# A change to a kernel

A Trainium2 kernel in raw Bass. Each change is traced through the code before it is run; then its result is given, and at the end why.

## The inputs

From the reference program:

~~~python
kernel_name = 'mk_adj_ffn_d1_adj_r2_9a0968'
~~~

The reference program's inputs, by name, type and shape:

~~~text
x: float32 [512, 128]
adj: int32 [512, 512]
L0_gnn_h_neigh: float32 [512, 128]
L0_gnn_Wq: float32 [128, 128]
L0_gnn_bq: float32 [128]
L0_gnn_Wk: float32 [128, 128]
L0_gnn_bk: float32 [128]
L0_gnn_Wv: float32 [128, 128]
L0_gnn_bv: float32 [128]
L0_gnn_Wo: float32 [128, 128]
L0_gnn_bo: float32 [128]
L0_gnn_E: float32 [2, 128]
L0_ffn_w1s: float32 [255, 128]
L0_ffn_b1s: float32 [255]
L0_ffn_w2s: float32 [255, 128, 128]
L0_ffn_b2s: float32 [255, 128]
~~~

## The kernel

This version passes the check below. Parts that the changes do not touch are left out, as marked.

~~~python
from contextlib import ExitStack
import concourse.bass as bass
from concourse import mybir
F32 = mybir.dt.float32
I32 = mybir.dt.int32
F16 = mybir.dt.float16
BF16 = mybir.dt.bfloat16
AX_X = mybir.AxisListType.X
ALU = mybir.AluOpType
ACT = mybir.ActivationFunctionType
P = 128
N_TOK = 512
N_NEIGH = 512
D = 128
HEADS = 8
DH = D // HEADS
TILES = N_TOK // P
NT = N_NEIGH // P
UNITS = TILES * HEADS
DEPTH = 7
LEVELS = DEPTH + 1
NODES = 2 ** LEVELS - 1
NODES_PAD = 2 ** LEVELS
LEAVES = 2 ** DEPTH
LEAF0 = LEAVES - 1
EPS = 1e-5
MASKED = 1e9
SCALE = float(DH) ** -0.5
RING = 4
W2_PARTS = 4
HALF = 4
STEP = 2 * HALF
BY_DVE = (2, 3)
BY_ACT = STEP - sum(BY_DVE)
SUMS = STEP
SUMMED_AFTER = ((), (0, 1), (2,), (3,))
STORED_AFTER = ((), (), (0, 1), (2, 3))
LAG = 2
PARTS = 3
PAIRS = ((0, 0), (0, 1), (0, 2), (1, 0), (1, 1), (2, 0))
STACK = len(PAIRS) * DH
K_RUNS = ((0, 3, 0, 1), (3, 2, 0, 1), (5, 1, 0, 1))
Q_RUNS = ((0, 1, 0, 3), (3, 1, 1, 2), (5, 1, 2, 1))
Q_SLICES = ((0, P), (P, N_TOK))
TILE_SLICES = tuple((lo // P, hi // P) for lo, hi in Q_SLICES)
GROUPS = ((0, 2), (2, 4))
BIASES = 2 * D + NODES
BV, BO, B1 = 0, D, 2 * D
def list_entries(nc, engine, nodes, at):
    at = nc.s_assert_within(at, 0, TILES * NODES_PAD - STEP,
                            skip_runtime_bounds_check_because="at is a multiple of STEP inside the lists")
    _, found = nc.values_load_multi_w_load_instructions(
        nodes[0:1, bass.ds(at, STEP)], engines=(engine,), min_val=0, max_val=NODES,
        skip_runtime_bounds_check_because="entries are node numbers, NODES past the list's end")
    return found
def list_lengths(nc, engine, entries):
    _, lengths = nc.values_load_multi_w_load_instructions(
        entries[0:1, 0:TILES], engines=(engine,), min_val=STEP, max_val=NODES_PAD)
    return lengths
# ... lines 60 to 67 left out
def gnn_ffn_kernel(nc, x, adj, neigh_t, w_t, cols, rows, w1_t, w2_t, b2, k_parts, q_parts, x1_rows, out):
    with ExitStack() as ctx:
        def sb(name, shape, dt=F32):
            return ctx.enter_context(nc.sbuf_tensor(name, shape, dt))
        def ps(name):
            return ctx.enter_context(nc.psum_tensor(name, [P, 512], F32))
        def sem(name):
            return ctx.enter_context(nc.semaphore(name))
        def view(tensor, lo, size, dt, pattern, **dims):
            return tensor.rearrange("p a n -> p (a n)").bitcast(dt)[:, lo:lo + size].rearrange(pattern, **dims)
        w2 = sb("w2", [P, NODES_PAD, D])
        x_sb = sb("x_sb", [P, TILES, D])
        mask = sb("mask", [P, TILES, N_NEIGH], BF16)
        msg = sb("msg", [P, N_NEIGH])
        w_sb = sb("w_sb", [P, 4, D])
        col_sb = sb("col_sb", [P, 4])
        row_sb = sb("row_sb", [P, BIASES])
# ... lines 85 to 88 left out
        before = sb("before", [P, P], F16)
# ... lines 90 to 100 left out
        h_sb, o_sb = (row_pair[:, i, :].rearrange("p (t d) -> p t d", d=D) for i in range(2))
        h_t = sb("h_t", [P, N_TOK])
        early = sb("early", [P, 2 * HEADS + PARTS, N_NEIGH], BF16)
        k_st = early[:, 0:HEADS, :]
        q_st = early[:, HEADS:2 * HEADS, :]
        k_p = early[:, 2 * HEADS:, :]
        q_p = sb("q_p", [P, PARTS, N_TOK], BF16)
        v_st = sb("v_st", [P, NT, HEADS, PARTS, DH], BF16)
        prob = sb("prob", [P, RING, N_NEIGH])
# ... lines 110 to 113 left out
        o_t = sb("o_t", [P, N_TOK])
        x1 = sb("x1", [P, TILES, D])
        sides = sb("sides", [P, TILES, LEAVES, 2], F16)
# ... lines 117 to 133 left out
        adj_sb = prob[:].bitcast(I32)
        k_f, q_f, v_f = o_t[:], x1[:].rearrange("p t d -> p (t d)"), o_sb[:].rearrange("p t d -> p (t d)")
# ... lines 136 to 141 left out
        h_p = view(q_p[:], 0, TILES * 2 * D, F16, "p (t i d) -> p t i d", i=2, d=D)
# ... lines 143 to 146 left out
        s_ps = ctx.enter_context(nc.psum_tensor("s_ps", [P, 4, 512], F32))
        score_ps = [s_ps[:, i, :] for i in range(2)]
        o_ps = [s_ps[:, 2 + i, 0:HEADS * PARTS * DH] for i in range(2)]
        turn_ps = [ps(f"turn_ps{i}") for i in range(2)]
        aux_ps = ps("aux_ps")
        misc_ps = ps("misc_ps")
        product_ps = [[s_ps[:, j, 0:D] for j in range(HALF)],
                      [b[:, 0:D] for b in (turn_ps[0], turn_ps[1], aux_ps, misc_ps)]]
        x_in, adj_in, w_in, neigh_in = sem("x_in"), sem("adj_in"), sem("w_in"), sem("neigh_in")
        col_in, row_in, b2_zero, b2_in, w1_in = (
            sem("col_in"), sem("row_in"), sem("b2_zero"), sem("b2_in"), sem("w1_in"))
        w2_in = [sem(f"w2_in{i}") for i in range(W2_PARTS)]
        consts, consts2, msg_ready, mask_ready = sem("consts"), sem("consts2"), sem("msg_ready"), sem("mask_ready")
        veps_ready, rstd_ready, h_ready, ht_ready = (
            sem("veps_ready"), sem("rstd_ready"), sem("h_ready"), sem("ht_ready"))
        x_biased, k_split, v_split = sem("x_biased"), sem("k_split"), sem("v_split")
        q_split, q_done, q_out, q_stacked = (
            [sem(f"{what}{i}") for i in range(len(Q_SLICES))] for what in ("q_split", "q_done", "q_out", "q_stacked"))
        k_done, h_turned, v_done = sem("k_done"), sem("h_turned"), sem("v_done")
        k_out, k_stacked = sem("k_out"), sem("k_stacked")
        scored, masked, exped, turned, hi_moved, lo_moved, summed = (
            sem("scored"), sem("masked"), sem("exped"), sem("turned"), sem("hi_moved"), sem("lo_moved"),
            sem("summed"))
# ... lines 170 to 193 left out
        def stack(eng, dst, src, runs, stacked, lo=0, hi=512):
            parts = src.rearrange("i (c h) n -> (i c) h n", h=HEADS)
            for r, n, i, times in runs:
                rows = parts[i * DH:(i + n) * DH, :, lo:hi]
                if times > 1:
                    rows = rows.unsqueeze(0).to_broadcast([times, n * DH, HEADS, hi - lo])
                eng.dma_start(dst[r * DH:(r + n * times) * DH, :, lo:hi], rows).then_inc(stacked, 16)
        def by_act(half):
            first = (HALF - BY_DVE[0]) * half
            return [(first + j - BY_DVE[half], j) for j in range(BY_DVE[half], HALF)]
        @block.sync
        def _(sp):
            sp.dma_start(msg[:], neigh_t).then_inc(neigh_in, 16)
            sp.dma_start(x_sb[:], x.rearrange("(t p) d -> p t d", p=P)).then_inc(x_in, 16)
            sp.dma_start(adj_sb, adj.rearrange("(t p) n -> p t n", p=P)).then_inc(adj_in, 16)
            sp.wait_ge(k_split, 2 * PARTS)
            sp.dma_start(k_parts.rearrange("i p n -> p i n"), k_p[:]).then_inc(k_out, 16)
            for i, (lo, hi) in enumerate(Q_SLICES):
                sp.wait_ge(q_split[i], 2 * PARTS)
                sp.dma_start(q_parts.rearrange("i p n -> p i n")[:, :, lo:hi], q_p[:, :, lo:hi]).then_inc(q_out[i], 16)
                if i == 0:
                    sp.wait_ge(k_out, 16)
                    stack(sp, k_st, k_parts, K_RUNS, k_stacked)
                sp.wait_ge(q_out[i], 16)
                stack(sp, q_st, q_parts, Q_RUNS, q_stacked[i], lo, hi)
            sp.wait_ge(k_stacked, 16 * len(K_RUNS))
            sp.wait_ge(b2_zero, 1)
            sp.dma_start(b2_sb[:, 0, :], b2[0:P, :]).then_inc(b2_in, 16)
            sp.dma_start(b2_sb[0:NODES - P, 1, :], b2[P:NODES, :]).then_inc(b2_in, 16)
            per = NODES_PAD // W2_PARTS
            for i in range(W2_PARTS):
                n0, n1 = i * per, min((i + 1) * per, NODES)
                sp.dma_start(w2[:, n0:n1, :], w2_t[:, n0 * D:n1 * D].rearrange("p (n o) -> p n o", o=D)
                             ).then_inc(w2_in[i], 16)
        @block.gpsimd
        def _(pool):
            nc.gpsimd.memset(ident[:], 0.0).then_inc(consts, 1)
            nc.gpsimd.memset(mhalf[:], -0.5).then_inc(consts, 1)
            pool.wait_ge(consts, 1)
            nc.gpsimd.affine_select(out=ident[:], in_=ident[:], compare_op=ALU.not_equal, fill=1.0,
                                    base=0, pattern=[[-1, P]], channel_multiplier=1).then_inc(consts, 1)
            nc.gpsimd.memset(b2_sb[:], 0.0).then_inc(b2_zero, 1)
            nc.gpsimd.memset(zero_col[:], 0.0).then_inc(zero_ready, 1)
            pool.wait_ge(consts, 3)
            for i, (t0, t1) in enumerate(TILE_SLICES):
                pool.wait_ge(veps_ready, i + 1)
                nc.gpsimd.tensor_tensor(rstd[:, t0:t1], veps[:, t0:t1], mhalf[:, t0:t1], ALU.pow
                                        ).then_inc(rstd_ready, 1)
            pool.wait_ge(row_in, 16)
            pool.wait_ge(h_ready, 2)
            nc.gpsimd.tensor_tensor(x_sb[:], x_sb[:], row_sb[:, BO:BO + D].unsqueeze(1).to_broadcast([P, TILES, D]),
                                    ALU.add).then_inc(x_biased, 1)
            for i in range(PARTS - 1):
                pool.wait_ge(v_split, 2 * i + 2)
                nc.gpsimd.tensor_tensor(v_f.rearrange("p (a c) -> p a c", c=DH),
                                        v_f.rearrange("p (a c) -> p a c", c=DH),
                                        v_st[:, :, :, i, :].rearrange("p m h c -> p (m h) c"),
                                        ALU.subtract).then_inc(v_split, 1)
            nc.gpsimd.memset(ones_h[:], 1.0).then_inc(consts2, 1)
            nc.gpsimd.memset(w2[:, NODES:NODES_PAD, :], 0.0).then_inc(consts2, 1)
            nc.gpsimd.memset(path[:], 0.0).then_inc(consts2, 1)
            nc.gpsimd.memset(before[:], 1.0).then_inc(consts2, 1)
            pool.wait_ge(consts2, 4)
            nc.gpsimd.memset(path[:, :, 0:1], 1.0).then_inc(consts2, 1)
            nc.gpsimd.affine_select(out=before[:], in_=before[:], compare_op=ALU.is_gt, fill=0.0,
# ... lines 259 to 295 left out
            tile_turns(nc, pool, list_lengths(nc, pool.engine, entries), nodes, add_scaled, store)
            pool.wait_ge(stored, 16 * TILES)
        @block.scalar
        def _(act):
            act.dma_start(col_sb[:], cols).then_inc(col_in, 16)
            act.dma_start(w_sb[:], w_t.rearrange("p (m o) -> p m o", m=4)).then_inc(w_in, 16)
            act.preload_act_table(ACT.Exp)
            act.dma_start(row_sb[:], rows.to_broadcast([P, BIASES])).then_inc(row_in, 16)
            act.dma_start(w1_sb[:], w1_t).then_inc(w1_in, 16)
            act.wait_ge(k_done, 1)
            nc.scalar.activation(k_f, aux_ps[:], ACT.Identity, bias=col_sb[:, 1:2]).then_inc(k_split, 1)
            for i in range(PARTS):
                act.wait_ge(k_split, 2 * i + 1)
                nc.scalar.activation(k_p[:, i, :], k_f, ACT.Copy).then_inc(k_split, 1)
            for i in range(PARTS):
                act.wait_ge(v_split, 2 * i + 1)
                nc.scalar.activation(v_st[:, :, :, i, :].rearrange("p m h c -> p (m h) c"),
                                     v_f.rearrange("p (a c) -> p a c", c=DH), ACT.Copy).then_inc(v_split, 1)
            for u in range(UNITS + LAG):
                if u >= LAG:
# ... lines 316 to 320 left out
                if u < UNITS:
                    t, h = divmod(u, HEADS)
                    act.wait_ge(masked, u + 1)
                    nc.scalar.activation(prob[:, u % RING, :], prob[:, u % RING, :], ACT.Exp,
                                         bias=negmax[:, t, h:h + 1], scale=-1.0,
                                         accum_out=psums[:, t, h:h + 1]).then_inc(exped, 1)
            act.preload_act_table(ACT.Gelu)
# ... lines 328 to 337 left out
            act.wait_ge(zero_ready, 1)
            act.wait_ge(summed, UNITS)
            act.wait_ge(lo_moved, UNITS)
            for i in range(len(Q_SLICES)):
                act.wait_ge(q_stacked[i], 16 * len(Q_RUNS))
            act.wait_ge(k_out, 16)
# ... lines 344 to 382 left out
        def _(pe):
            def keep_busy(n):
                for _ in range(n):
                    nc.tensor.matmul(s_ps[:, 3, :], ones_h[:], count_row[:], start=True, stop=True)
            def transposes(bank, src, done, t0=0, t1=TILES):
                for t in range(t0, t1):
                    last = nc.tensor.transpose(bank[:, t * P:(t + 1) * P], src[:, t, :], ident[:])
                last.then_inc(done, 1)
            pe.wait_ge(consts, 3)
            pe.wait_ge(w_in, 16)
            pe.wait_ge(msg_ready, 1)
            nc.tensor.matmul(aux_ps[:], w_sb[:, 1, :], msg[:], start=True, stop=True).then_inc(k_done, 1)
            for i, ((lo, hi), (t0, t1)) in enumerate(zip(Q_SLICES, TILE_SLICES)):
                pe.wait_ge(h_ready, i + 1)
                transposes(turn_ps[i], h_sb, h_turned, t0, t1)
                if i == 1:
                    for m in range(NT):
                        last = nc.tensor.matmul(turn_ps[0][:, m * D:(m + 1) * D], msg[:, m * P:(m + 1) * P],
                                                w_sb[:, 2, :], start=True, stop=True)
                    last.then_inc(v_done, 1)
                    pe.wait_ge(k_split, 1)
                pe.wait_ge(ht_ready, i + 1)
                nc.tensor.matmul((misc_ps, aux_ps)[i][:, 0:hi - lo], w_sb[:, 0, :], h_t[:, lo:hi],
                                 start=True, stop=True).then_inc(q_done[i], 1)
            def scores(u):
                t, h = divmod(u, HEADS)
                if u >= 2:
                    pe.wait_ge(masked, u - 1)
                if u == HEADS:
                    pe.wait_ge(q_stacked[1], 16 * len(Q_RUNS))
                nc.tensor.matmul(score_ps[u % 2], q_st[0:STACK, h, t * P:(t + 1) * P], k_st[0:STACK, h, :],
                                 start=True, stop=True).then_inc(scored, 1)
            def weighted_values(u):
                t, h = divmod(u, HEADS)
                pe.wait_ge(lo_moved, u + 1)
                if h == 0 and t >= 2:
                    pe.wait_ge(o_moved, t - 1)
                for i in range(2):
                    for m in range(NT):
                        last = nc.tensor.matmul(o_ps[t % 2][:, h * PARTS * DH:(h + 1) * PARTS * DH],
                                                prob_t[:, u % 2, i, m * P:(m + 1) * P],
                                                v_st[:, m, h].rearrange("p i c -> p (i c)"),
                                                start=(i == 0 and m == 0), stop=(i == 1 and m == NT - 1))
                last.then_inc(summed, 1)
            pe.wait_ge(k_stacked, 16 * len(K_RUNS))
            pe.wait_ge(q_stacked[0], 16 * len(Q_RUNS))
            scores(0)
            scores(1)
            for u in range(UNITS):
                if u + 2 < UNITS:
                    scores(u + 2)
# ... lines 434 to 436 left out
                if u == 0:
                    pe.wait_ge(v_split, 1)
                if u == 1:
                    pe.wait_ge(ht_ready, 2)
# ... lines 441 to 444 left out
                if u == LAG:
                    pe.wait_ge(v_split, 2 * PARTS)
                if u >= LAG:
                    weighted_values(u - LAG)
            for u in range(UNITS - LAG, UNITS):
# ... lines 450 to 457 left out
            for i, (t0, t1) in enumerate(GROUPS):
                pe.wait_ge(ot_ready, i + 1)
                for t in range(t0, t1):
                    last = nc.tensor.matmul((misc_ps, aux_ps)[i][:, t * D:(t + 1) * D], o_t[:, t * P:(t + 1) * P],
                                            w_sb[:, 3, :], start=True, stop=True)
# ... lines 463 to 576 left out
        def _(dve):
# ... lines 578 to 590 left out
            def normalise(src, nth, t0=0, t1=TILES):
                dve.wait_ge(rstd_ready, nth)
                for t in range(t0, t1):
                    ins = nc.vector.tensor_scalar(h_sb[:, t, :], src[:, t, :], mv[:, t, 0:1],
                                                  rstd[:, t:t + 1], ALU.subtract, ALU.mult)
                ins.then_inc(h_ready, 1)
            def split(src, parts, done, at=0):
                for i in range(len(parts)):
                    nc.vector.tensor_copy(parts[i], src).then_inc(done, 1)
                    at += 1
                    if i < len(parts) - 1:
                        dve.wait_ge(done, at)
                        nc.vector.tensor_tensor(src, src, parts[i], ALU.subtract).then_inc(done, 1)
                        at += 1
                        dve.wait_ge(done, at)
            for half in range(2):
                dve.sem_inc(added[half], STEP)
            dve.wait_ge(neigh_in, 16)
            dve.wait_ge(col_in, 16)
            nc.vector.tensor_scalar(msg[:], msg[:], col_sb[:, 3:4], None, ALU.add).then_inc(msg_ready, 1)
            dve.wait_ge(x_in, 16)
            for t0, t1 in TILE_SLICES:
                statistics(x_sb, t0, t1)
            def turn_back(i):
                lo, hi = Q_SLICES[i]
                dve.wait_ge(h_turned, i + 1)
                nc.vector.tensor_copy(h_t[:, lo:hi], turn_ps[i][:, lo:hi]).then_inc(ht_ready, 1)
            def key_rest(i):
                dve.wait_ge(k_split, 2 * i + 2)
                nc.vector.tensor_tensor(k_f, k_f, k_p[:, i, :], ALU.subtract).then_inc(k_split, 1)
            def query_parts(i):
                lo, hi = Q_SLICES[i]
                dve.wait_ge(q_done[i], 1)
                nc.vector.tensor_scalar(q_f[:, lo:hi], (misc_ps, aux_ps)[i][:, 0:hi - lo], col_sb[:, 0:1], -SCALE,
                                        ALU.add, ALU.mult).then_inc(q_split[i], 1)
                dve.wait_ge(q_split[i], 1)
                split(q_f[:, lo:hi], [q_p[:, j, lo:hi] for j in range(PARTS)], q_split[i], 1)
            normalise(x_sb, 1, *TILE_SLICES[0])
            key_rest(0)
            turn_back(0)
            normalise(x_sb, 2, *TILE_SLICES[1])
            key_rest(1)
            query_parts(0)
            turn_back(1)
            dve.wait_ge(v_done, 1)
            dve.wait_ge(row_in, 16)
            nc.vector.tensor_tensor(v_f.rearrange("p (m d) -> p m d", d=D),
                                    turn_ps[0][:].rearrange("p (m d) -> p m d", d=D),
                                    row_sb[:, BV:BV + D].unsqueeze(1).to_broadcast([P, NT, D]), ALU.add
                                    ).then_inc(v_split, 1)
            query_parts(1)
            dve.wait_ge(adj_in, 16)
            nc.vector.tensor_scalar(mask[:], adj_sb, 0.0, MASKED, ALU.is_equal, ALU.mult).then_inc(mask_ready, 1)
            dve.wait_ge(mask_ready, 1)
            for u in range(UNITS + LAG):
                if u < UNITS:
                    t, h = divmod(u, HEADS)
                    dve.wait_ge(scored, u + 1)
                    if u >= RING:
                        dve.wait_ge(turned, u - RING + 1)
                    nc.vector.tensor_tensor_reduce(out=prob[:, u % RING, :], in0=score_ps[u % 2],
                                                   in1=mask[:, t, :], scale=1.0, scalar=3.0e38,
                                                   op0=ALU.add, op1=ALU.min,
                                                   accum_out=negmax[:, t, h:h + 1]).then_inc(masked, 1)
                if u >= LAG:
                    v = u - LAG
# ... lines 657 to 789 left out
_INS = ("x", "adj", "neigh_t", "w_t", "cols", "rows", "w1_t", "w2_t", "b2")
def kernel(**inputs):
# ... lines 792 to 795 left out
    by_channel = np.arange(D).reshape(HEADS, DH).T.reshape(-1)
    wq, wk = g["L0_gnn_Wq"][by_channel], g["L0_gnn_Wk"][by_channel]
    bq, bk = g["L0_gnn_bq"][by_channel], g["L0_gnn_bk"][by_channel]
    laid = {
# ... lines 800 to 803 left out
        "cols": np.stack([bq, bk, g["L0_gnn_E"][0], g["L0_gnn_E"][1]], axis=1),
# ... lines 805 to 810 left out
    arrays, args = {}, []
    for name in _INS:
        a = np.ascontiguousarray(laid[name])
        arrays[f"in_{name}"] = a
        args.append(nc.dram_tensor(f"in_{name}", a.shape, mybir.dt.from_np(a.dtype), kind="ExternalInput").ap())
    for name in ("k_parts", "q_parts"):
        args.append(nc.dram_tensor(name, (PARTS, D, 512), BF16, kind="Internal").ap())
    args.append(nc.dram_tensor("x1_rows", (N_TOK, D), F32, kind="Internal").ap())
    args.append(nc.dram_tensor("out_x", (N_TOK, D), F32, kind="ExternalOutput").ap())
# ... lines 820 to 823 left out
~~~

## The check

Each version is built for the chip and then run in the instruction-level simulator with its race detector on. The run must end, and the outputs must be finite and agree with the reference within bounds. A version can fail by a data race, a semaphore race, a deadlock, NaN or inf, wrong values, a read of memory that it has not written, or a refusal by the build. The simulator fills memory that was never written with NaN and refuses most reads of bytes that still belong to an earlier tile. The race detector takes semaphore waits and drains, with what follows from them, as order. Queue order serves between TensorE's matmuls and transposes, except in the row-tile case below; on another engine it does not order a compute instruction's write after an earlier compute instruction's read, whatever the distance. It also counts as data races, when nothing orders them, two engines on one PSUM bank and 32-partition quadrant, reads included; two matmuls from different row tiles of one tiling mode into one bank and quadrant; and two Pool instructions in which different Q7 cores both read or both write the same 16 partitions, the cores being counted from each operand's start partition. A wait on an engine's compute instruction covers its earlier compute instructions. Most reads of SBUF or PSUM bytes last written under another tensor's name are refused, padding included.

## Change 1, to the kernel above

~~~diff
--- before.py
+++ after.py
@@ -36,14 +36,19 @@
 SUMMED_AFTER = ((), (0, 1), (2,), (3,))
 STORED_AFTER = ((), (), (0, 1), (2, 3))
 LAG = 2
+LATE = (2, 6)
+WARM_UP = 12
 PARTS = 3
-PAIRS = ((0, 0), (0, 1), (0, 2), (1, 0), (1, 1), (2, 0))
-STACK = len(PAIRS) * DH
-K_RUNS = ((0, 3, 0, 1), (3, 2, 0, 1), (5, 1, 0, 1))
-Q_RUNS = ((0, 1, 0, 3), (3, 1, 1, 2), (5, 1, 2, 1))
+SIDE = 2
+BANDS = 4
+BAND = P // BANDS
+PRODUCTS = ((0, 0), (0, 1), (1, 2))
+SPLIT_AT = 3 * (NODES_PAD // W2_PARTS)
 Q_SLICES = ((0, P), (P, N_TOK))
 TILE_SLICES = tuple((lo // P, hi // P) for lo, hi in Q_SLICES)
 GROUPS = ((0, 2), (2, 4))
+WQ, WK, WV, WO = 0, SIDE, 2 * SIDE, 2 * SIDE + 1
+BQ, BK, EDGE = 0, SIDE, 2 * SIDE
 BIASES = 2 * D + NODES
 BV, BO, B1 = 0, D, 2 * D
 def list_entries(nc, engine, nodes, at):
@@ -65,7 +70,7 @@
             turn(s, list_entries(nc, eng.engine, nodes, e - start + s * NODES_PAD), e)
         after(s, end)
         start = end
-def gnn_ffn_kernel(nc, x, adj, neigh_t, w_t, cols, rows, w1_t, w2_t, b2, k_parts, q_parts, x1_rows, out):
+def gnn_ffn_kernel(nc, x, adj, neigh_t, w_t, cols, rows, w1_t, w2_t, b2, x1_rows, out):
     with ExitStack() as ctx:
         def sb(name, shape, dt=F32):
             return ctx.enter_context(nc.sbuf_tensor(name, shape, dt))
@@ -79,8 +84,13 @@
         x_sb = sb("x_sb", [P, TILES, D])
         mask = sb("mask", [P, TILES, N_NEIGH], BF16)
         msg = sb("msg", [P, N_NEIGH])
-        w_sb = sb("w_sb", [P, 4, D])
-        col_sb = sb("col_sb", [P, 4])
+        w_sb = sb("w_sb", [P, 2 * SIDE + 2, D])
+        col_sb = sb("col_sb", [P, 2 * SIDE + 2])
+        lane = sb("lane", [P, 1], I32)
+        odd = sb("odd", [P, 1], I32)
+        from_even = sb("from_even", [P, 1])
+        from_odd = sb("from_odd", [P, 1])
+        bq_scaled = sb("bq_scaled", [P, SIDE])
         row_sb = sb("row_sb", [P, BIASES])
         w1_sb = sb("w1_sb", [P, NODES])
         b2_sb = sb("b2_sb", [P, 2, D])
@@ -100,11 +110,7 @@
         row_pair = sb("row_pair", [P, 2, TILES * D])
         h_sb, o_sb = (row_pair[:, i, :].rearrange("p (t d) -> p t d", d=D) for i in range(2))
         h_t = sb("h_t", [P, N_TOK])
-        early = sb("early", [P, 2 * HEADS + PARTS, N_NEIGH], BF16)
-        k_st = early[:, 0:HEADS, :]
-        q_st = early[:, HEADS:2 * HEADS, :]
-        k_p = early[:, 2 * HEADS:, :]
-        q_p = sb("q_p", [P, PARTS, N_TOK], BF16)
+        early = sb("early", [P, SUMS + 1, TILES * D])
         v_st = sb("v_st", [P, NT, HEADS, PARTS, DH], BF16)
         prob = sb("prob", [P, RING, N_NEIGH])
         prob_t = sb("prob_t", [P, 2, 2, N_NEIGH], F16)
@@ -113,6 +119,7 @@
         live = sb("live", [P, TILES, HEADS])
         o_t = sb("o_t", [P, N_TOK])
         x1 = sb("x1", [P, TILES, D])
+        h_p = sb("h_p", [P, TILES, 2, D], F16)
         sides = sb("sides", [P, TILES, LEAVES, 2], F16)
         path = sb("path", [P, TILES, NODES_PAD], F16)
         path_s = sb("path_s", [P, TILES, NODES_PAD], F16)
@@ -131,25 +138,34 @@
         counts_sb = sb("counts_sb", [P, 2, TILES + 1])
         entries = sb("entries", [1, TILES], I32)
         token_s = sb("token_s", [P, TILES], I32)
-        adj_sb = prob[:].bitcast(I32)
-        k_f, q_f, v_f = o_t[:], x1[:].rearrange("p t d -> p (t d)"), o_sb[:].rearrange("p t d -> p (t d)")
+        k_st = view(early[:], 0, 2 * SIDE * N_NEIGH, BF16, "p (i g n) -> p i g n", i=2, g=SIDE)
+        q_st = view(early[:], 2 * SIDE * N_NEIGH, 3 * SIDE * N_TOK, BF16, "p (i g n) -> p i g n", i=3, g=SIDE)
+        spare = w2[:, SPLIT_AT:, :]
+        adj_sb = view(spare, 0, TILES * N_NEIGH, I32, "p (t n) -> p t n", n=N_NEIGH)
+        k_f = view(spare, 2048, SIDE * N_NEIGH, F32, "p (g n) -> p g n", g=SIDE)
+        k_r = view(spare, 3072, SIDE * N_NEIGH, F32, "p (g n) -> p g n", g=SIDE)
+        q_f = view(spare, 4096, SIDE * N_TOK, F32, "p (g n) -> p g n", g=SIDE)
+        q_r = view(spare, 5120, SIDE * N_TOK, F32, "p (g n) -> p g n", g=SIDE)
+        k_0 = view(spare, 2 * 6144, SIDE * N_NEIGH, BF16, "p (g n) -> p g n", g=SIDE)
+        k_1 = view(spare, 2 * 6656, SIDE * N_NEIGH, BF16, "p (g n) -> p g n", g=SIDE)
+        idle = early[:, 0, :].bitcast(BF16)[:, 0:N_NEIGH]
+        v_f = o_sb[:].rearrange("p t d -> p (t d)")
         perm = view(prob[:], 0, TILES * N_TOK, F16, "p (t s) -> p t s", s=N_TOK)
         chosen = view(prob[:], TILES * N_TOK, 2 * TILES * NODES_PAD, F16, "p (c k) -> p c k", c=2)
         nodes = view(row_pair[0:1], 0, TILES * NODES_PAD, I32, "p (a n) -> p (a n)", a=1)
         scores_b = view(mask[:], 0, TILES * NODES_PAD, F32, "p (t n) -> p t n", n=NODES_PAD)
         prod = prob_t[:].rearrange("p a b n -> p (a b n)").bitcast(F32).rearrange("p (t n) -> p t n", n=NODES_PAD)
         coef_t = prod.rearrange("p t n -> p (t n)").rearrange("p (c n) -> p c n", c=2)
-        h_p = view(q_p[:], 0, TILES * 2 * D, F16, "p (t i d) -> p t i d", i=2, d=D)
         place_l = o_t[:].rearrange("p (t n) -> p t n", n=LEAVES)
         hs_t = msg
         acc = view(early[:], 0, (SUMS + 1) * TILES * D, F32, "p (j t d) -> p j t d", t=TILES, d=D)
         result = x1
         s_ps = ctx.enter_context(nc.psum_tensor("s_ps", [P, 4, 512], F32))
-        score_ps = [s_ps[:, i, :] for i in range(2)]
-        o_ps = [s_ps[:, 2 + i, 0:HEADS * PARTS * DH] for i in range(2)]
+        score_ps = [s_ps[:, i, :] for i in range(RING)]
         turn_ps = [ps(f"turn_ps{i}") for i in range(2)]
         aux_ps = ps("aux_ps")
         misc_ps = ps("misc_ps")
+        o_ps = [b[:, 0:HEADS * PARTS * DH] for b in (aux_ps, misc_ps)]
         product_ps = [[s_ps[:, j, 0:D] for j in range(HALF)],
                       [b[:, 0:D] for b in (turn_ps[0], turn_ps[1], aux_ps, misc_ps)]]
         x_in, adj_in, w_in, neigh_in = sem("x_in"), sem("adj_in"), sem("w_in"), sem("neigh_in")
@@ -159,11 +175,15 @@
         consts, consts2, msg_ready, mask_ready = sem("consts"), sem("consts2"), sem("msg_ready"), sem("mask_ready")
         veps_ready, rstd_ready, h_ready, ht_ready = (
             sem("veps_ready"), sem("rstd_ready"), sem("h_ready"), sem("ht_ready"))
-        x_biased, k_split, v_split = sem("x_biased"), sem("k_split"), sem("v_split")
-        q_split, q_done, q_out, q_stacked = (
-            [sem(f"{what}{i}") for i in range(len(Q_SLICES))] for what in ("q_split", "q_done", "q_out", "q_stacked"))
-        k_done, h_turned, v_done = sem("k_done"), sem("h_turned"), sem("v_done")
-        k_out, k_stacked = sem("k_out"), sem("k_stacked")
+        x_biased, v_split, v_done, h_turned, idle_ready = (
+            sem("x_biased"), sem("v_split"), sem("v_done"), sem("h_turned"), sem("idle_ready"))
+        lane_ready, sides_ready, bq_ready = sem("lane_ready"), sem("sides_ready"), sem("bq_ready")
+        k_done = sem("k_done")
+        k_moved, k_first, k_second, k_third = (
+            [sem(f"{what}{g}") for g in range(SIDE)] for what in ("k_moved", "k_first", "k_second", "k_third"))
+        q_done, q_moved, q_first, q_second, q_mixed, q_third = (
+            [sem(f"{what}{i}") for i in range(len(Q_SLICES))]
+            for what in ("q_done", "q_moved", "q_first", "q_second", "q_mixed", "q_third"))
         scored, masked, exped, turned, hi_moved, lo_moved, summed = (
             sem("scored"), sem("masked"), sem("exped"), sem("turned"), sem("hi_moved"), sem("lo_moved"),
             sem("summed"))
@@ -191,38 +211,31 @@
             for what in ("multiplied", "multiplied_last", "added", "scaled", "pooled"))
         tile_done, stored = sem("tile_done"), sem("stored")
         block = ctx.enter_context(nc.Block())
-        def stack(eng, dst, src, runs, stacked, lo=0, hi=512):
-            parts = src.rearrange("i (c h) n -> (i c) h n", h=HEADS)
-            for r, n, i, times in runs:
-                rows = parts[i * DH:(i + n) * DH, :, lo:hi]
-                if times > 1:
-                    rows = rows.unsqueeze(0).to_broadcast([times, n * DH, HEADS, hi - lo])
-                eng.dma_start(dst[r * DH:(r + n * times) * DH, :, lo:hi], rows).then_inc(stacked, 16)
         def by_act(half):
             first = (HALF - BY_DVE[0]) * half
             return [(first + j - BY_DVE[half], j) for j in range(BY_DVE[half], HALF)]
         @block.sync
         def _(sp):
+            sp.dma_start(x_sb[:], x.rearrange("(t p) d -> p t d", p=P)).then_inc(x_in, 16)
             sp.dma_start(msg[:], neigh_t).then_inc(neigh_in, 16)
-            sp.dma_start(x_sb[:], x.rearrange("(t p) d -> p t d", p=P)).then_inc(x_in, 16)
             sp.dma_start(adj_sb, adj.rearrange("(t p) n -> p t n", p=P)).then_inc(adj_in, 16)
-            sp.wait_ge(k_split, 2 * PARTS)
-            sp.dma_start(k_parts.rearrange("i p n -> p i n"), k_p[:]).then_inc(k_out, 16)
-            for i, (lo, hi) in enumerate(Q_SLICES):
-                sp.wait_ge(q_split[i], 2 * PARTS)
-                sp.dma_start(q_parts.rearrange("i p n -> p i n")[:, :, lo:hi], q_p[:, :, lo:hi]).then_inc(q_out[i], 16)
-                if i == 0:
-                    sp.wait_ge(k_out, 16)
-                    stack(sp, k_st, k_parts, K_RUNS, k_stacked)
-                sp.wait_ge(q_out[i], 16)
-                stack(sp, q_st, q_parts, Q_RUNS, q_stacked[i], lo, hi)
-            sp.wait_ge(k_stacked, 16 * len(K_RUNS))
             sp.wait_ge(b2_zero, 1)
             sp.dma_start(b2_sb[:, 0, :], b2[0:P, :]).then_inc(b2_in, 16)
             sp.dma_start(b2_sb[0:NODES - P, 1, :], b2[P:NODES, :]).then_inc(b2_in, 16)
+            sp.wait_ge(adj_in, 16)
+            sp.wait_ge(w1_in, 16)
             per = NODES_PAD // W2_PARTS
             for i in range(W2_PARTS):
                 n0, n1 = i * per, min((i + 1) * per, NODES)
+                if n0 == SPLIT_AT:
+                    sp.wait_ge(mask_ready, 2)
+                    for g in range(SIDE):
+                        sp.wait_ge(k_first[g], 2)
+                        sp.wait_ge(k_third[g], 1)
+                    for part in range(len(Q_SLICES)):
+                        sp.wait_ge(q_second[part], 1)
+                        sp.wait_ge(q_mixed[part], 1)
+                        sp.wait_ge(q_third[part], 1)
                 sp.dma_start(w2[:, n0:n1, :], w2_t[:, n0 * D:n1 * D].rearrange("p (n o) -> p n o", o=D)
                              ).then_inc(w2_in[i], 16)
         @block.gpsimd
@@ -232,6 +245,7 @@
             pool.wait_ge(consts, 1)
             nc.gpsimd.affine_select(out=ident[:], in_=ident[:], compare_op=ALU.not_equal, fill=1.0,
                                     base=0, pattern=[[-1, P]], channel_multiplier=1).then_inc(consts, 1)
+            nc.gpsimd.iota(lane[:], [[1, 1]], base=0, channel_multiplier=1).then_inc(lane_ready, 1)
             nc.gpsimd.memset(b2_sb[:], 0.0).then_inc(b2_zero, 1)
             nc.gpsimd.memset(zero_col[:], 0.0).then_inc(zero_ready, 1)
             pool.wait_ge(consts, 3)
@@ -239,16 +253,19 @@
                 pool.wait_ge(veps_ready, i + 1)
                 nc.gpsimd.tensor_tensor(rstd[:, t0:t1], veps[:, t0:t1], mhalf[:, t0:t1], ALU.pow
                                         ).then_inc(rstd_ready, 1)
-            pool.wait_ge(row_in, 16)
-            pool.wait_ge(h_ready, 2)
-            nc.gpsimd.tensor_tensor(x_sb[:], x_sb[:], row_sb[:, BO:BO + D].unsqueeze(1).to_broadcast([P, TILES, D]),
-                                    ALU.add).then_inc(x_biased, 1)
             for i in range(PARTS - 1):
                 pool.wait_ge(v_split, 2 * i + 2)
                 nc.gpsimd.tensor_tensor(v_f.rearrange("p (a c) -> p a c", c=DH),
                                         v_f.rearrange("p (a c) -> p a c", c=DH),
                                         v_st[:, :, :, i, :].rearrange("p m h c -> p (m h) c"),
                                         ALU.subtract).then_inc(v_split, 1)
+            pool.wait_ge(q_first[1], 1)
+            nc.gpsimd.tensor_tensor(q_st[:, 1, :, P:], q_f[:, :, P:], q_st[:, 0, :, P:], ALU.subtract
+                                    ).then_inc(q_second[1], 1)
+            pool.wait_ge(row_in, 16)
+            pool.wait_ge(h_ready, 2)
+            nc.gpsimd.tensor_tensor(x_sb[:], x_sb[:], row_sb[:, BO:BO + D].unsqueeze(1).to_broadcast([P, TILES, D]),
+                                    ALU.add).then_inc(x_biased, 1)
             nc.gpsimd.memset(ones_h[:], 1.0).then_inc(consts2, 1)
             nc.gpsimd.memset(w2[:, NODES:NODES_PAD, :], 0.0).then_inc(consts2, 1)
             nc.gpsimd.memset(path[:], 0.0).then_inc(consts2, 1)
@@ -298,19 +315,41 @@
         @block.scalar
         def _(act):
             act.dma_start(col_sb[:], cols).then_inc(col_in, 16)
-            act.dma_start(w_sb[:], w_t.rearrange("p (m o) -> p m o", m=4)).then_inc(w_in, 16)
+            act.dma_start(w_sb[:], w_t.rearrange("p (m o) -> p m o", o=D)).then_inc(w_in, 16)
             act.preload_act_table(ACT.Exp)
             act.dma_start(row_sb[:], rows.to_broadcast([P, BIASES])).then_inc(row_in, 16)
             act.dma_start(w1_sb[:], w1_t).then_inc(w1_in, 16)
-            act.wait_ge(k_done, 1)
-            nc.scalar.activation(k_f, aux_ps[:], ACT.Identity, bias=col_sb[:, 1:2]).then_inc(k_split, 1)
-            for i in range(PARTS):
-                act.wait_ge(k_split, 2 * i + 1)
-                nc.scalar.activation(k_p[:, i, :], k_f, ACT.Copy).then_inc(k_split, 1)
-            for i in range(PARTS):
+            def keys(g):
+                act.wait_ge(k_done, g + 1)
+                nc.scalar.activation(k_0[:, g, :], score_ps[g], ACT.Identity, bias=col_sb[:, BK + g:BK + g + 1]
+                                     ).then_inc(k_moved[g], 1)
+                nc.scalar.activation(k_f[:, g, :], score_ps[g], ACT.Identity, bias=col_sb[:, BK + g:BK + g + 1]
+                                     ).then_inc(k_moved[g], 1)
+            def key_second(g):
+                act.wait_ge(k_first[g], 2)
+                nc.scalar.activation(k_1[:, g, :], k_r[:, g, :], ACT.Copy).then_inc(k_second[g], 1)
+            def query(i, g, bank):
+                lo, hi = Q_SLICES[i]
+                act.wait_ge(q_done[i], g + 1)
+                nc.scalar.activation(q_f[:, g, lo:hi], bank, ACT.Identity, bias=bq_scaled[:, g:g + 1], scale=-SCALE
+                                     ).then_inc(q_moved[i], 1)
+            def query_first(i):
+                lo, hi = Q_SLICES[i]
+                act.wait_ge(q_moved[i], SIDE)
+                nc.scalar.activation(q_st[:, 0, :, lo:hi], q_f[:, :, lo:hi], ACT.Copy).then_inc(q_first[i], 1)
+            def value_part(i):
                 act.wait_ge(v_split, 2 * i + 1)
                 nc.scalar.activation(v_st[:, :, :, i, :].rearrange("p m h c -> p (m h) c"),
                                      v_f.rearrange("p (a c) -> p a c", c=DH), ACT.Copy).then_inc(v_split, 1)
+            act.wait_ge(col_in, 16)
+            keys(0)
+            act.wait_ge(bq_ready, 1)
+            for g in range(SIDE):
+                query(0, g, turn_ps[1][:, g * P:(g + 1) * P])
+            query_first(0)
+            key_second(0)
+            keys(1)
+            value_part(0)
             for u in range(UNITS + LAG):
                 if u >= LAG:
                     v = u - LAG
@@ -324,6 +363,16 @@
                     nc.scalar.activation(prob[:, u % RING, :], prob[:, u % RING, :], ACT.Exp,
                                          bias=negmax[:, t, h:h + 1], scale=-1.0,
                                          accum_out=psums[:, t, h:h + 1]).then_inc(exped, 1)
+                if u == 0:
+                    value_part(1)
+                if u == 1:
+                    key_second(1)
+                if u == 2:
+                    query(1, 0, misc_ps[:, P:])
+                    value_part(2)
+                if u == 3:
+                    query(1, 1, misc_ps[:, P:])
+                    query_first(1)
             act.preload_act_table(ACT.Gelu)
             for i, (t0, t1) in enumerate(GROUPS):
                 act.wait_ge(o_turned, i + 1)
@@ -338,9 +387,6 @@
             act.wait_ge(zero_ready, 1)
             act.wait_ge(summed, UNITS)
             act.wait_ge(lo_moved, UNITS)
-            for i in range(len(Q_SLICES)):
-                act.wait_ge(q_stacked[i], 16 * len(Q_RUNS))
-            act.wait_ge(k_out, 16)
             for j in range(1, SUMS):
                 nc.scalar.activation(acc[:, j], zero_col[:].unsqueeze(2).to_broadcast([P, TILES, D]), ACT.Copy
                                      ).then_inc(acc_zero, 1)
@@ -388,33 +434,59 @@
                 for t in range(t0, t1):
                     last = nc.tensor.transpose(bank[:, t * P:(t + 1) * P], src[:, t, :], ident[:])
                 last.then_inc(done, 1)
+            def queries(i, g, bank):
+                lo, hi = Q_SLICES[i]
+                nc.tensor.matmul(bank, w_sb[:, WQ + g, :], h_t[:, lo:hi], start=True, stop=True
+                                 ).then_inc(q_done[i], 1)
+            pe.wait_ge(idle_ready, 1)
+            for _ in range(WARM_UP):
+                nc.tensor.matmul(score_ps[3], idle[:, 0:P], idle, start=True, stop=True)
             pe.wait_ge(consts, 3)
             pe.wait_ge(w_in, 16)
             pe.wait_ge(msg_ready, 1)
-            nc.tensor.matmul(aux_ps[:], w_sb[:, 1, :], msg[:], start=True, stop=True).then_inc(k_done, 1)
-            for i, ((lo, hi), (t0, t1)) in enumerate(zip(Q_SLICES, TILE_SLICES)):
-                pe.wait_ge(h_ready, i + 1)
-                transposes(turn_ps[i], h_sb, h_turned, t0, t1)
-                if i == 1:
-                    for m in range(NT):
-                        last = nc.tensor.matmul(turn_ps[0][:, m * D:(m + 1) * D], msg[:, m * P:(m + 1) * P],
-                                                w_sb[:, 2, :], start=True, stop=True)
-                    last.then_inc(v_done, 1)
-                    pe.wait_ge(k_split, 1)
-                pe.wait_ge(ht_ready, i + 1)
-                nc.tensor.matmul((misc_ps, aux_ps)[i][:, 0:hi - lo], w_sb[:, 0, :], h_t[:, lo:hi],
-                                 start=True, stop=True).then_inc(q_done[i], 1)
-            def scores(u):
-                t, h = divmod(u, HEADS)
-                if u >= 2:
-                    pe.wait_ge(masked, u - 1)
-                if u == HEADS:
-                    pe.wait_ge(q_stacked[1], 16 * len(Q_RUNS))
-                nc.tensor.matmul(score_ps[u % 2], q_st[0:STACK, h, t * P:(t + 1) * P], k_st[0:STACK, h, :],
-                                 start=True, stop=True).then_inc(scored, 1)
+            nc.tensor.matmul(score_ps[0], w_sb[:, WK, :], msg[:], start=True, stop=True).then_inc(k_done, 1)
+            pe.wait_ge(h_ready, 1)
+            transposes(turn_ps[0], h_sb, h_turned, *TILE_SLICES[0])
+            nc.tensor.matmul(score_ps[1], w_sb[:, WK + 1, :], msg[:], start=True, stop=True).then_inc(k_done, 1)
+            pe.wait_ge(ht_ready, 1)
+            for g in range(SIDE):
+                queries(0, g, turn_ps[1][:, g * P:(g + 1) * P])
+            for m in range(NT):
+                last = nc.tensor.matmul(score_ps[2][:, m * D:(m + 1) * D], msg[:, m * P:(m + 1) * P],
+                                        w_sb[:, WV, :], start=True, stop=True)
+            last.then_inc(v_done, 1)
+            pe.wait_ge(h_ready, 2)
+            transposes(misc_ps, h_sb, h_turned, *TILE_SLICES[1])
+            def scores(pair):
+                units = (2 * pair, 2 * pair + 1)
+                for u in units:
+                    if u >= RING:
+                        pe.wait_ge(masked, u - RING + 1)
+                for u in units:
+                    if u in (0, BANDS):
+                        pe.wait_ge(k_first[u // BANDS], 2)
+                        pe.wait_ge(k_third[u // BANDS], 1)
+                        pe.wait_ge(k_moved[u // BANDS], 2)
+                    if u in (0, HEADS):
+                        pe.wait_ge(q_first[u // HEADS], 1)
+                        pe.wait_ge(q_second[u // HEADS], 1)
+                        pe.wait_ge(q_third[u // HEADS], 1)
+                    if u == 2:
+                        pe.wait_ge(v_split, 1)
+                for i, (k, q) in enumerate(PRODUCTS):
+                    for u in units:
+                        t, h = divmod(u, HEADS)
+                        g, band = divmod(h, BANDS)
+                        rows = slice(band * BAND, (band + 1) * BAND)
+                        ins = nc.tensor.matmul(score_ps[u % RING], q_st[rows, q, g, t * P:(t + 1) * P],
+                                               k_st[rows, k, g, :], start=(i == 0), stop=(i == len(PRODUCTS) - 1))
+                        if i == len(PRODUCTS) - 1:
+                            ins.then_inc(scored, 1)
             def weighted_values(u):
                 t, h = divmod(u, HEADS)
                 pe.wait_ge(lo_moved, u + 1)
+                if (t, h) == (1, 0):
+                    pe.wait_ge(q_moved[1], SIDE)
                 if h == 0 and t >= 2:
                     pe.wait_ge(o_moved, t - 1)
                 for i in range(2):
@@ -424,28 +496,32 @@
                                                 v_st[:, m, h].rearrange("p i c -> p (i c)"),
                                                 start=(i == 0 and m == 0), stop=(i == 1 and m == NT - 1))
                 last.then_inc(summed, 1)
-            pe.wait_ge(k_stacked, 16 * len(K_RUNS))
-            pe.wait_ge(q_stacked[0], 16 * len(Q_RUNS))
             scores(0)
             scores(1)
             for u in range(UNITS):
-                if u + 2 < UNITS:
-                    scores(u + 2)
+                if u >= 2 and u % 2 == 0 and u + 2 < UNITS and u not in LATE:
+                    scores(u // 2 + 1)
                 pe.wait_ge(exped, u + 1)
                 if u >= 2:
                     pe.wait_ge(lo_moved, u - 1)
-                if u == 0:
-                    pe.wait_ge(v_split, 1)
                 if u == 1:
-                    pe.wait_ge(ht_ready, 2)
+                    pe.wait_ge(q_moved[0], SIDE)
                 for m in range(NT):
                     last = nc.tensor.transpose(turn_ps[u % 2][:, m * P:(m + 1) * P],
                                                prob[:, u % RING, m * P:(m + 1) * P], ident[:])
                 last.then_inc(turned, 1)
+                if u in (1, 2):
+                    if u == 1:
+                        pe.wait_ge(ht_ready, 2)
+                    else:
+                        pe.wait_ge(q_moved[1], 1)
+                    queries(1, u - 1, misc_ps[:, P:])
                 if u == LAG:
                     pe.wait_ge(v_split, 2 * PARTS)
                 if u >= LAG:
                     weighted_values(u - LAG)
+                if u in LATE:
+                    scores(u // 2 + 1)
             for u in range(UNITS - LAG, UNITS):
                 weighted_values(u)
             pe.wait_ge(consts2, 10)
@@ -459,7 +535,7 @@
                 pe.wait_ge(ot_ready, i + 1)
                 for t in range(t0, t1):
                     last = nc.tensor.matmul((misc_ps, aux_ps)[i][:, t * D:(t + 1) * D], o_t[:, t * P:(t + 1) * P],
-                                            w_sb[:, 3, :], start=True, stop=True)
+                                            w_sb[:, WO, :], start=True, stop=True)
                 last.then_inc(projected, 1)
             for i, (t0, t1) in enumerate(GROUPS):
                 keep_busy((11, 3)[i])
@@ -603,52 +679,88 @@
                         nc.vector.tensor_tensor(src, src, parts[i], ALU.subtract).then_inc(done, 1)
                         at += 1
                         dve.wait_ge(done, at)
+            def mixed(out, part, side, whole):
+                return nc.vector.scalar_tensor_tensor(out=out, in0=part, scalar=side[:, 0:1], in1=whole,
+                                                      op0=ALU.mult, op1=ALU.add)
+            nc.vector.memset(idle, 0.0).then_inc(idle_ready, 1)
+            dve.wait_ge(lane_ready, 1)
+            then(nc.vector.tensor_scalar(odd[:], lane[:], BAND // 2, None, ALU.bitwise_and))
+            nc.vector.tensor_scalar(from_odd[:], odd[:], 0.0, -1.0, ALU.is_gt, ALU.mult).then_inc(sides_ready, 1)
+            nc.vector.tensor_scalar(from_even[:], odd[:], 0.0, -1.0, ALU.is_equal, ALU.mult).then_inc(sides_ready, 1)
             for half in range(2):
                 dve.sem_inc(added[half], STEP)
-            dve.wait_ge(neigh_in, 16)
             dve.wait_ge(col_in, 16)
-            nc.vector.tensor_scalar(msg[:], msg[:], col_sb[:, 3:4], None, ALU.add).then_inc(msg_ready, 1)
+            nc.vector.tensor_scalar(bq_scaled[:], col_sb[:, BQ:BQ + SIDE], -SCALE, None, ALU.mult).then_inc(bq_ready, 1)
             dve.wait_ge(x_in, 16)
             for t0, t1 in TILE_SLICES:
                 statistics(x_sb, t0, t1)
-            def turn_back(i):
+            dve.wait_ge(neigh_in, 16)
+            nc.vector.tensor_scalar(msg[:], msg[:], col_sb[:, EDGE:EDGE + 1], None, ALU.add).then_inc(msg_ready, 1)
+            def turn_back(i, bank):
                 lo, hi = Q_SLICES[i]
                 dve.wait_ge(h_turned, i + 1)
-                nc.vector.tensor_copy(h_t[:, lo:hi], turn_ps[i][:, lo:hi]).then_inc(ht_ready, 1)
-            def key_rest(i):
-                dve.wait_ge(k_split, 2 * i + 2)
-                nc.vector.tensor_tensor(k_f, k_f, k_p[:, i, :], ALU.subtract).then_inc(k_split, 1)
-            def query_parts(i):
+                nc.vector.tensor_copy(h_t[:, lo:hi], bank).then_inc(ht_ready, 1)
+            def keys_first(g):
+                dve.wait_ge(k_moved[g], 2)
+                mixed(k_st[:, 0, g, :], k_0[:, g, :], from_odd, k_f[:, g, :]).then_inc(k_first[g], 1)
+                mixed(k_r[:, g, :], k_0[:, g, :], from_even, k_f[:, g, :]).then_inc(k_first[g], 1)
+            def keys_third(g):
+                dve.wait_ge(k_second[g], 1)
+                dve.wait_ge(k_first[g], 2)
+                mixed(k_st[:, 1, g, :], k_1[:, g, :], from_even, k_r[:, g, :]).then_inc(k_third[g], 1)
+            def query_mixed(i):
                 lo, hi = Q_SLICES[i]
-                dve.wait_ge(q_done[i], 1)
-                nc.vector.tensor_scalar(q_f[:, lo:hi], (misc_ps, aux_ps)[i][:, 0:hi - lo], col_sb[:, 0:1], -SCALE,
-                                        ALU.add, ALU.mult).then_inc(q_split[i], 1)
-                dve.wait_ge(q_split[i], 1)
-                split(q_f[:, lo:hi], [q_p[:, j, lo:hi] for j in range(PARTS)], q_split[i], 1)
-            normalise(x_sb, 1, *TILE_SLICES[0])
-            key_rest(0)
-            turn_back(0)
-            normalise(x_sb, 2, *TILE_SLICES[1])
-            key_rest(1)
-            query_parts(0)
-            turn_back(1)
+                dve.wait_ge(q_first[i], 1)
+                mixed(q_r[:, :, lo:hi], q_st[:, 0, :, lo:hi], from_odd, q_f[:, :, lo:hi]).then_inc(q_mixed[i], 1)
+            def query_third(i):
+                lo, hi = Q_SLICES[i]
+                dve.wait_ge(q_second[i], 1)
+                dve.wait_ge(q_mixed[i], 1)
+                mixed(q_st[:, 2, :, lo:hi], q_st[:, 1, :, lo:hi], from_odd, q_r[:, :, lo:hi]).then_inc(q_third[i], 1)
+            def masks(i):
+                t0, t1 = TILE_SLICES[i]
+                nc.vector.tensor_scalar(mask[:, t0:t1], adj_sb[:, t0:t1], 0.0, MASKED, ALU.is_equal, ALU.mult
+                                        ).then_inc(mask_ready, 1)
+            for i, (t0, t1) in enumerate(TILE_SLICES):
+                normalise(x_sb, 1 + i, t0, t1)
+            dve.wait_ge(sides_ready, 2)
+            turn_back(0, turn_ps[0][:, 0:P])
+            keys_first(0)
+            dve.wait_ge(q_first[0], 1)
+            nc.vector.tensor_tensor(q_st[:, 1, :, 0:P], q_f[:, :, 0:P], q_st[:, 0, :, 0:P], ALU.subtract
+                                    ).then_inc(q_second[0], 1)
+            query_mixed(0)
+            query_third(0)
+            keys_third(0)
+            dve.wait_ge(adj_in, 16)
+            masks(0)
             dve.wait_ge(v_done, 1)
             dve.wait_ge(row_in, 16)
             nc.vector.tensor_tensor(v_f.rearrange("p (m d) -> p m d", d=D),
-                                    turn_ps[0][:].rearrange("p (m d) -> p m d", d=D),
+                                    score_ps[2].rearrange("p (m d) -> p m d", d=D),
                                     row_sb[:, BV:BV + D].unsqueeze(1).to_broadcast([P, NT, D]), ALU.add
                                     ).then_inc(v_split, 1)
-            query_parts(1)
-            dve.wait_ge(adj_in, 16)
-            nc.vector.tensor_scalar(mask[:], adj_sb, 0.0, MASKED, ALU.is_equal, ALU.mult).then_inc(mask_ready, 1)
-            dve.wait_ge(mask_ready, 1)
             for u in range(UNITS + LAG):
+                if u in (0, HEADS):
+                    dve.wait_ge(mask_ready, 1 + u // HEADS)
+                if u == 1:
+                    keys_first(1)
+                if u == 2:
+                    turn_back(1, misc_ps[:, P:])
+                if u == 3:
+                    keys_third(1)
+                if u == 4:
+                    masks(1)
+                if u == 5:
+                    query_mixed(1)
+                if u == 7:
+                    query_third(1)
                 if u < UNITS:
                     t, h = divmod(u, HEADS)
                     dve.wait_ge(scored, u + 1)
                     if u >= RING:
                         dve.wait_ge(turned, u - RING + 1)
-                    nc.vector.tensor_tensor_reduce(out=prob[:, u % RING, :], in0=score_ps[u % 2],
+                    nc.vector.tensor_tensor_reduce(out=prob[:, u % RING, :], in0=score_ps[u % RING],
                                                    in1=mask[:, t, :], scale=1.0, scalar=3.0e38,
                                                    op0=ALU.add, op1=ALU.min,
                                                    accum_out=negmax[:, t, h:h + 1]).then_inc(masked, 1)
@@ -793,15 +905,15 @@
     import concourse.bacc as bacc
     from concourse.bass_utils import run_bass_kernel_spmd as run
     g = {k: np.asarray(v) for k, v in inputs.items()}
-    by_channel = np.arange(D).reshape(HEADS, DH).T.reshape(-1)
-    wq, wk = g["L0_gnn_Wq"][by_channel], g["L0_gnn_Wk"][by_channel]
-    bq, bk = g["L0_gnn_bq"][by_channel], g["L0_gnn_bk"][by_channel]
+    twice = np.repeat(np.arange(HEADS).reshape(HEADS, 1, 1) * DH + np.arange(DH), 2, axis=1).reshape(-1)
+    wq, wk = g["L0_gnn_Wq"][twice], g["L0_gnn_Wk"][twice]
+    bq, bk = (g[name][twice].reshape(SIDE, P) for name in ("L0_gnn_bq", "L0_gnn_bk"))
     laid = {
         "x": g["x"],
         "adj": g["adj"],
         "neigh_t": g["L0_gnn_h_neigh"].T,
         "w_t": np.concatenate([wq.T, wk.T, g["L0_gnn_Wv"].T, g["L0_gnn_Wo"].T], axis=1),
-        "cols": np.stack([bq, bk, g["L0_gnn_E"][0], g["L0_gnn_E"][1]], axis=1),
+        "cols": np.stack([*bq, *bk, g["L0_gnn_E"][1], g["L0_gnn_E"][0]], axis=1),
         "rows": np.concatenate([g["L0_gnn_bv"], g["L0_gnn_bo"], g["L0_ffn_b1s"]])[None],
         "w1_t": g["L0_ffn_w1s"].T,
         "w2_t": g["L0_ffn_w2s"].transpose(1, 0, 2).reshape(D, NODES * D),
@@ -813,8 +925,6 @@
         a = np.ascontiguousarray(laid[name])
         arrays[f"in_{name}"] = a
         args.append(nc.dram_tensor(f"in_{name}", a.shape, mybir.dt.from_np(a.dtype), kind="ExternalInput").ap())
-    for name in ("k_parts", "q_parts"):
-        args.append(nc.dram_tensor(name, (PARTS, D, 512), BF16, kind="Internal").ap())
     args.append(nc.dram_tensor("x1_rows", (N_TOK, D), F32, kind="Internal").ap())
     args.append(nc.dram_tensor("out_x", (N_TOK, D), F32, kind="ExternalOutput").ap())
     gnn_ffn_kernel(nc, *args)
~~~

### Trace

1. The diff, in order:
   - Constants: PAIRS, STACK and the RUNS tables go. BANDS=4, BAND=32, PRODUCTS, SPLIT_AT=192, LATE and WARM_UP come.
   - SBUF: `w_sb` grows to 6 columns blocks, `col_sb` to 6 columns, with new `lane`, `odd`, `from_even`, `from_odd`, `bq_scaled`, `h_p`. `early` is reshaped to [P, 9, 512] F32, and `q_p` goes.
   - Views: `k_st`, `q_st`, `idle` lie in `early`. `adj_sb`, `k_f`, `k_r`, `q_f`, `q_r`, `k_0`, `k_1` lie in `w2[:, 192:]`.
   - PSUM: `score_ps` takes four banks of `s_ps`, and `o_ps` moves to `aux_ps` and `misc_ps`.
   - Semaphores: per-group `k_*` and per-slice `q_*`.
   - SP: the DRAM round trip is removed, and new waits precede the last w2 load.
   - Pool: `iota`, one q subtraction, and `x_biased` later.
   - ACT: `keys`, `query`, `query_first`, `key_second`, `value_part`.
   - PE: warm-up, two key matmuls, values into `score_ps[2]`, and scores in pairs of 32-row tiles.
   - DVE: side masks, `mixed`, and work spread over u.
   - Host: doubled weight rows, columns reordered, DRAM scratch removed.

2. Space. `early` goes from 19·512·2 = 19456 bytes to 9·512·4 = 18432, and `q_p` frees 3072. `w_sb` adds 1024, `h_p` adds 2048, and the rest is under 100 bytes. The total shrinks.

3. Do the views overlap? In `spare`, counted in 4-byte words: adj 0–2048, k_f to 3072, k_r to 4096, q_f to 5120, q_r to 6144, k_0 to 6656, k_1 to 7168. Pool's memset of node 255 starts at word 63·128 = 8064. In `early`, in bf16 elements, k_st is 0–2048 and q_st 2048–5120 of 9216. All are disjoint, except that `idle` shares k_st's first 512 elements. `keys_first(0)` writes those after `k_moved[0]`, which follows `k_done`, which follows the warm-up matmuls on PE. That is closed by the key matmul's increment.

4. Does the last w2 load overwrite live scratch? At i=3, n0=192, SP waits for both masks (`mask_ready` 2), `k_first` 2 and `k_third` for each group, and `q_second`, `q_mixed`, `q_third` for each slice. `k_first[g]` covers k_f and k_0 reads, `k_third[g]` covers k_r and k_1 reads, and `q_second` and `q_mixed` cover q_f. `q_third` covers q_r. The ACT reads of q_f precede `q_first`, on which the mixed step waits, and its reads of k_r precede `k_second`. Every reader is covered.

5. Row tiles. Unit u uses band h % 4 and bank u % 4. Since HEADS is 8, both are u % 4, so bank 0 always gets rows 0–31 and bank 3 rows 96–127. Two different 32-row tiles never write one bank. For a single unit, the three products use one row tile, so the accumulation stays in one tile. The start partitions 0/32/64/96 are legal.

6. Which earlier contents of the score banks must be drained before the scores overwrite them?
   - bank 0: `nc.tensor.matmul(score_ps[0], w_sb[:, WK, :], ...)`, read by ACT `keys(0)`.
   - bank 1: `nc.tensor.matmul(score_ps[1], w_sb[:, WK + 1, :], ...)`, read by ACT `keys(1)`.
   - bank 2: the values, read by DVE, which increments `v_split`.
   - bank 3: the warm-up, with no reader.

   Bank 2 is guarded by `if u == 2: pe.wait_ge(v_split, 1)`. Bank 0 is guarded at u=0 by `pe.wait_ge(k_moved[0], 2)`.

7. Bank 1 is first rewritten by unit 1, in `scores(0)`, whose units are (0, 1). Run its waits. For u=0, `u in (0, BANDS)` holds: `k_first[0]` ≥ 2, `k_third[0]` ≥ 1, `k_moved[0]` ≥ 2. Also `q_first[0]`, `q_second[0]`, `q_third[0]` ≥ 1. For u=1, neither 1 in (0, 4) nor 1 in (0, 8) nor u == 2 holds, and u < RING. Nothing is waited for. The wait `k_moved[1]` ≥ 2 comes only at u=4, in `scores(2)`, three calls later.

8. Does another chain cover ACT's reads in `keys(1)`? ACT's order is `keys(0)`, two `query(0, g)`, `query_first(0)`, `key_second(0)`, `keys(1)`, `value_part(0)`. The latest ACT increment that PE's waits reach is `k_second[0]`, through DVE's `keys_third(0)` and `k_third[0]`. That instruction stands before `keys(1)`, so it says nothing about the two activations reading `score_ps[1]`. `q_first[0]` is earlier still.

9. Other links: DVE before `keys_third(0)` waits on `k_moved[0]`, `k_first[0]`, `q_first[0]`, `q_second[0]`, `q_mixed[0]` and `k_second[0]`, and none on `k_moved[1]`. Its first wait for that is `keys_first(1)` at u=1, after it has waited for `scored` ≥ 1. PE's `h_ready` 2 and `ht_ready` 1 come from DVE normalisation and turn-back, with no link to `keys(1)`. PE's code from its start to `scores(0)` is printed whole, and so is ACT's up to its loop. The gaps cannot hide a wait here. The Trainium skill's PSUM page also treats a TensorE write beside a ScalarE read in one bank and quadrant as a collision needing a semaphore. So unit 1's matmul and the reads in `keys(1)` are unordered, and a lucky schedule would not order them for the detector.

10. Other banks, briefly. `turn_ps[1]` holds q slice 0, and u=1 waits `q_moved[0]` ≥ 2. `misc_ps[:, P:]` holds the turned h, drained by `ht_ready` 2, then queries g=0 and g=1 separated by `q_moved[1]` ≥ 1. `weighted_values(8)` waits `q_moved[1]` ≥ 2 before using `misc_ps`. These are guarded.

11. Is there a cycle? PE at u=1 needs `exped` 2 and `ht_ready` 2, which DVE gives at u=2 before waiting `scored` 3, and `scores(1)` was already issued. PE's late `scores(2)` needs `k_third[1]`, given by DVE at u=3 after ACT's `key_second(1)` at u=1. `scores(4)` at u=6 needs `q_third[1]`, given by DVE at u=7 before it waits `scored` 8, which `scores(3)` supplies at u=4. Pool's `q_second[1]` needs `q_first[1]` from ACT's u=3, plus `v_split` up to 4 from ACT's u=0. The printed order progresses.

12. Weighing: space, views, row tiles and progress hold. The bodies of `tile_turns`, `statistics`, `then` and the tail are left out and not judged. The one certain fault is met early: `score_ps[1]` is overwritten by unit 1 with no order after the `keys(1)` reads. The reads could also pick up scores as keys, but the unordered accesses come first. A data race on PSUM is forecast.

Verdict before the run: it fails with a data race (chance of passing: 4 in 100).

### Result

The version failed with a data race.

~~~text
PsumBankConflict: PSUM bank conflict (core 0): Activation READ(turn_ps1) and the earlier PE WRITE(turn_ps1) both use PSUM bank 5, partitions 0-31, and nothing orders them: the earlier instruction is PE instruction #17 and engine Activation is only synchronized with PE instructions through #16.
Prior Instruction I-895 :  PE Matmult out=[dt.float32@turn_ps1_set+128:[[512, 128], [1, 128]]] in=[dt.float32@h_t_set:[[512, 128], [1, 128]], dt.float32@w_sb_set+128:[[768, 128], [1, 128]]] start_tensor_calc=True stop_tensor_calc=True tile_size=(128, 128) tile_position=(0, 0)  update:S[q_done0]++1
Current Instruction I-376 : ACT Activation wait:S[q_done0]>=1 out=[dt.float32@w2_set+28672:[[32768, 128], [1, 128]]] in=[dt.float32@turn_ps1_set:[[512, 128], [1, 128]], dt.float32@bq_scaled_set:[[2, 128], [1, 1]], -0.25, 0] func=ActivationFunctionType.Identity  update:S[q_moved0]++1
~~~

## Trying a fix

The message names ACT's read of `turn_ps1` columns 0-127 after `q_done0` >= 1 and PE's write at +128 in the same bank 5. Counting PE: 12 warm-ups, key matmul #13, one transpose #14, second key matmul #15, `queries(0, 0)` #16, `queries(0, 1)` #17. The new `act.wait_ge(q_done[i], g + 1)` covers only #16 at g=0, while #17 writes the bank's other columns. ACT must wait for both before its first read. Slice 1 must keep `g + 1`, since its second matmul waits for `q_moved[1]`; hence the wait goes before the slice 0 loop. The same kind of slip stands in steps 7 to 9: unit 1 rewrites `score_ps[1]` without waiting for `k_moved[1]` >= 2, so that wait is added too.

~~~diff
--- before.py
+++ after.py
@@ -345,4 +345,5 @@
             keys(0)
             act.wait_ge(bq_ready, 1)
+            act.wait_ge(q_done[0], SIDE)
             for g in range(SIDE):
                 query(0, g, turn_ps[1][:, g * P:(g + 1) * P])
@@ -472,4 +473,6 @@
                         pe.wait_ge(q_second[u // HEADS], 1)
                         pe.wait_ge(q_third[u // HEADS], 1)
+                    if u == 1:
+                        pe.wait_ge(k_moved[1], 2)
                     if u == 2:
                         pe.wait_ge(v_split, 1)
~~~

`q_done[0]` reaches 2 without PE needing anything from ACT between the two matmuls, so slice 0's reads follow both writes. `keys(1)` needs only `k_done` 2, given before `scores(0)`, and ACT reaches it after `k_first[0]`, which does not depend on scores; the new PE wait closes no cycle. Printed uses of the other banks appear ordered. The remaining risk is a fault hidden in the tail, where `aux_ps`, `misc_ps` and the views are reused in lines left out. Chance of passing: 77 in 100.

The patched version passed the check.

The run confirms that the two waits together pass the check; neither was tested alone, and the patched version was not run on a chip. By the printed code, the patch supplies both missing orders. The read of the first query group can no longer overlap the second matmul, and unit 0's first matmul now also waits for `keys(1)`, because `scores(0)` finishes both units' waits first. The slice 0 wait could equally stand in `query`, but only for `i == 0`: for slice 1 it would deadlock, since `queries(1, 1)` is issued only after `q_moved[1]` reaches 1.

## Why change 1 failed

The deciding rule comes from the check and the Trainium skill's PSUM page: two engines on one bank and quadrant need an order, whatever the columns. Before the change each slice had one query matmul, in its own bank, so a wait for 1 covered every write there.

The fault is not only the detector's. That page measures TensorE-write against ScalarE-read raising `PSUM_COLLISION`, with mostly wrong read data. This kernel on a chip: not run.

The trace in hindsight. The race named was not the reported one. Steps 6 to 9 decided the forecast: unit 1 overwrites `score_ps[1]` unordered with `keys(1)`. By the code that fault is real. The message does not show it, and the wait `pe.wait_ge(k_moved[1], 2)` at unit 1 removes it from the patched version.

Step 10 is false: "`turn_ps[1]` holds q slice 0 ... These are guarded". `q_moved[0]` guards only later reuse; ACT's wait at 1 leaves the second query matmul unordered.

Step 12 is false: "The one certain fault". There are two, and the `turn_ps1` one was reported first.

Step 7 is false: "three calls later". `scores(2)` is two calls after `scores(0)`.

To carry over. When a change puts several matmul outputs in one PSUM bank and 32-partition quadrant, check that another engine's first read waits for every matmul issued there without a wait between, not just for its own columns. Check also each bank's drain before its first reuse.
